# A change to a kernel

A Trainium2 kernel in raw Bass. Each change is traced through the code before it is run; then its result is given, and at the end why.

## The inputs

The reference program's inputs, by name, type and shape:

~~~text
x: float32 [3125, 128]
src: int32 [100000]
dst: int32 [100000]
edge_type_8: int32 [100000]
L0_gnn_W1: float32 [128, 128]
L0_gnn_b1: float32 [128]
L0_gnn_g1: float32 [128]
L0_gnn_beta1: float32 [128]
L0_gnn_W2: float32 [128, 128]
L0_gnn_b2: float32 [128]
L0_gnn_g2: float32 [128]
L0_gnn_beta2: float32 [128]
L0_gnn_W3: float32 [128, 128]
L0_gnn_b3: float32 [128]
L0_gnn_g3: float32 [128]
L0_gnn_beta3: float32 [128]
L1_gnn_W: float32 [128, 128]
L1_gnn_b: float32 [128]
L2_gnn_eps: float32 [1]
L2_gnn_W1: float32 [128, 128]
L2_gnn_b1: float32 [128]
L2_gnn_g1: float32 [128]
L2_gnn_beta1: float32 [128]
L2_gnn_W2: float32 [128, 128]
L2_gnn_b2: float32 [128]
L2_gnn_g2: float32 [128]
L2_gnn_beta2: float32 [128]
L3_gnn_W1: float32 [8, 128, 256]
L3_gnn_root1: float32 [128, 256]
L3_gnn_b1: float32 [256]
L3_gnn_W2: float32 [8, 256, 128]
L3_gnn_root2: float32 [256, 128]
L3_gnn_b2: float32 [128]
~~~

## The kernel

This version passes the check below. Parts that the changes do not touch are left out, as marked.

~~~python
from contextlib import ExitStack
import concourse.bass as bass
from concourse import mybir
ALU = mybir.AluOpType
ACT = mybir.ActivationFunctionType
AX = mybir.AxisListType
F32 = mybir.dt.float32
F16 = mybir.dt.float16
I32 = mybir.dt.int32
U32 = mybir.dt.uint32
P = 128
EPS = 1e-5
REL = 8
WA, WA_LOG2, GA = 8, 3, 2
WR, WR_LOG2 = 64, 6
REGS = 32
ACT_SHARE = (4, 9)
AHEAD = 4
FX = 1024.0
class Mark:
    def __init__(self, sem):
        self.sem, self.n = sem, 0
    def up(self, by=1):
        self.n += by
        return self.n
def turn_table(nb, solo):
    pieces, freed, at = [], [("act", 0)] * 6, {"act": 0, "dve": 0}
# ... lines 28 to 43 left out
def gnn_stack(nc, io, out):
    N, D = io["x"].shape
    E = io["src"].shape[0]
    NB = -(-N // P)
    NP = NB * P
    FULL = N // P
    TAILN = N - FULL * P
    T = -(-E // P)
    TB = -(-T // P)
    TFULL = (E // P) // P
    TROWS = E // P - TFULL * P
    TREST = E - (E // P) * P
    TLAST = T - TFULL * P
    JA = T + -(-N // WA) - 1
    JR = T + -(-N // WR) - 1
    H = io["L3_gnn_W1"].shape[2]
    HB = H // P
    CH = 512
    NCH = -(-NP // CH)
    chunk = [(c * CH, min(CH, NP - c * CH)) for c in range(NCH)]
    quads = [range(b, min(b + 4, NB)) for b in range(0, NB, 4)]
    NQ = len(quads)
    G = WR * REL // P
    GN = P // REL
    NW4 = NB * P // WR
    WPB = P // WR
    RR = REL + 1
    GB = WPB * G
    ctx = ExitStack()
    with ctx:
        def sem(name):
            return ctx.enter_context(nc.semaphore(name))
        def sb(name, shape, dt, where=None):
            return (where or ctx).enter_context(nc.sbuf_tensor(name, shape, dt))
        pair = [ctx.enter_context(nc.psum_tensor(f"banks{i}", [P, 2 * CH], F32)) for i in range(4)]
        bank = [pair[i // 2][:, i % 2 * CH:(i % 2 + 1) * CH] for i in range(8)]
        ident = sb("ident", [P, P], F32)
        ident16 = sb("ident16", [P, P], F16)
        ones16 = sb("ones16", [P, 1], F16)
# ... lines 83 to 95 left out
        scr_w = nc.dram_tensor("scr_windows", [1, JR], I32, kind="Internal").ap()
        scr_i = nc.dram_tensor("scr_index", [P, 2, JR], I32, kind="Internal").ap()
        scr_c = nc.dram_tensor("scr_code", [P, JR], F32, kind="Internal").ap()
        table1 = nc.dram_tensor("table1", [NP, 2 * D], F16, kind="Internal").ap()
        table2 = nc.dram_tensor("table2", [NP * REL, 2 * D], F16, kind="Internal").ap()
        ROW_NAMES = ["L0_gnn_b1", "L0_gnn_g1", "L0_gnn_beta1", "L0_gnn_b2", "L0_gnn_g2", "L0_gnn_beta2",
                     "L0_gnn_b3", "L0_gnn_g3", "L0_gnn_beta3", "L1_gnn_b", "L3_gnn_b2"]
        ROW = {name: rows[:, k, :] for k, name in enumerate(ROW_NAMES)}
        COL_NAMES = ["L2_gnn_b1", "L2_gnn_g1", "L2_gnn_beta1", "L2_gnn_b2", "L2_gnn_g2", "L2_gnn_beta2"]
        COL = {name: colp[:, k:k + 1] for k, name in enumerate(COL_NAMES)}
# ... lines 106 to 138 left out
        S_LO, S_HI, TYPE, D_LO, D_HI, TILE = 0, 1, 2, (3, 5), (4, 6), 7
        piece = carve([P, 8, TB, P // 2], F16)
        NPICK = 5
# ... lines 142 to 149 left out
        LG = 2 * GA
        NLO, NHI, NST = 4, 8, 2
        AHEAD_LO, AHEAD_HI = 2, 6
        NC = NB * WA * GA
        NG_LO = JA // LG
# ... lines 155 to 169 left out
        W_NAMES = ["L0_gnn_W1", "L0_gnn_W2", "L0_gnn_W3", "L1_gnn_W", "L2_gnn_W1", "L2_gnn_W2"]
        WT = {name: weights[:, k, :] for k, name in enumerate(W_NAMES)}
# ... lines 172 to 174 left out
        NG = 6
        NPAIR = 3
# ... lines 177 to 182 left out
        win = carve([1, JR], I32)
        place = carve([P, REL, P])
        inv = carve([P, NW4 * G])
        w1 = carve([P, RR * H])
# ... lines 187 to 189 left out
        ones_all = carve([P, P])
        parts = carve([P, 2, REL * 2, D // 2], F16)
        w1p = sb("w1p", [P, 2, RR, H], F16, rel)
        w2p = w1.bitcast(F16).rearrange("p (q h r d) -> p q h r d", q=2, h=HB, r=RR)
        rowT = w2.bitcast(F16).rearrange("p (s q r n) -> p s q r n", s=2, q=2, r=RR)
        hTp = sb("hTp", [P, 2, 2, HB, P], F16, rel)
        h32 = sb("h32", [P, HB, P], F32, rel)
# ... lines 197 to 203 left out
        sq1, sqr = zT[:, 0:RR * H], zT[:, RR * H:RR * H + HB * D]
        sq2 = w1p.rearrange("p q r o -> p (q r o)").bitcast(F32)[:, 0:HB * REL * D]
        sqb = h32[:, 0, 0:HB]
        root_out = znode
        PRODUCTS = ((1, 0), (0, 1), (0, 0))
        W2C = REL * D
        assert W2C == 2 * CH
        x_in, param_in, prev_in, plan_out, weight_in = (
# ... lines 212 to 216 left out
        PARAMS = 16 * (len(ROW_NAMES) + len(COL_NAMES) + HB + 1)
        const_set, cleared, own_dve, own_act, own_pool = (
            sem(n) for n in ("const_set", "cleared", "own_dve", "own_act", "own_pool"))
        ends_set, picked_abs, picked_hot, picked, sums_read, rows_set, planned = (
            sem(n) for n in ("ends_set", "picked_abs", "picked_hot", "picked", "sums_read", "rows_set", "planned"))
# ... lines 222 to 234 left out
        mlp_sum, mlp_out, mlp_scale, mlp_relu, mlp_turned, x_added = (
            sem(n) for n in ("mlp_sum", "mlp_out", "mlp_scale", "mlp_relu", "mlp_turned", "x_added"))
        rel_set, place_set, ones_set, sums_zero = (sem(n) for n in ("rel_set", "place_set", "ones_set", "sums_zero"))
        hot_set, scattered, accumulated = (sem(n) for n in ("hot_set", "scattered", "accumulated"))
        squared, square_sum, bound_set, bound_root, scale_set, w_high, w_low = (
# ... lines 240 to 246 left out
        PICKS = [(1, a0, min(CH, JR - a0)) for a0 in range(0, JR, CH)]
        NREL = len(PICKS)
        PICKS += [(0, a0, min(CH, JA - a0)) for a0 in range(0, JA, CH)]
        SUMS_OF = ({0: [S_LO], 1: [S_HI], 2: [D_LO[0], D_HI[0]], 3: [TILE]},
                   {0: [S_LO, S_HI], 1: [TYPE], 2: [D_LO[1], D_HI[1]], 3: [TILE]})
        def by_act(g):
            return g * ACT_SHARE[0] % ACT_SHARE[1] < ACT_SHARE[0]
# ... lines 254 to 257 left out
        TURNS = [turn_table(NB, 0), turn_table(NB, 18)]
        AGG = {"L0_1": 0, "L0_2": 1, "L0_3": 2, "L1": 3, "L2": 4}
        EVEN = -(-NCH // 2)
        ODD = NCH // 2
        def flip(v, n):
            return v[:, 0:n * P].rearrange("p (n q) -> p n q", q=P)
        def bcast(row, n):
            return row.unsqueeze(1).broadcast_to([P, n, D])
        def percol(col):
            return col.unsqueeze(2).broadcast_to([P, col.shape[1], D])
        SQUARES = []
        SQUARES.append(("W1", bank[6], [sq1[:, c:c + H] for c in range(0, RR * H, H)]))
# ... lines 270 to 274 left out
        NB_ODD, NB_EVEN = NB // 2, NB - NB // 2
        NORM_ACT_LAST = 2 * NB_ODD + 3 * NB_ODD
        NORM_DVE_LAST = 2 * NB_EVEN + NB + 3 * NB_EVEN
        block = ctx.enter_context(nc.Block())
        @block.sync
        def _(e):
# ... lines 281 to 305 left out
            e.dma_start(win[:, :], scr_w).then_inc(list_in, 16)
            e.dma_start(w1_r[:, 0:REL, :], io["L3_gnn_W1"].rearrange("r k o -> k r o")).then_inc(l3_in, 16)
            e.dma_start(w1_r[:, REL, :], io["L3_gnn_root1"]).then_inc(l3_in, 16)
            for h in range(HB):
                e.dma_start(w2_r[:, h, 0:REL, :],
                            io["L3_gnn_W2"][:, h * P:h * P + P, :].rearrange("r k o -> k r o")).then_inc(l3_in, 16)
            e.dma_start(w2_r[:, :, REL, :], io["L3_gnn_root2"].rearrange("(h k) o -> k h o", k=P)).then_inc(l3_in, 16)
            for i, quad in enumerate(quads):
                q0, q1 = quad[0], quad[-1] + 1
# ... lines 315 to 317 left out
            for nb in range(NB):
                s = nb % 2
                e.wait_ge(tab_low, 2 * nb + 2)
                e.dma_start(table2[nb * P * REL:(nb + 1) * P * REL, :].rearrange("(p r) f -> p (r f)", r=REL),
                            parts[:, s, :, :].rearrange("p r d -> p (r d)")).then_inc(table2_out[s], 16)
            n_dve, n_act = 0, 0
# ... lines 324 to 339 left out
        def _(e):
# ... lines 341 to 371 left out
                def count(b):
                    last = [p for p in pieces if p["i"] == b][-1]["row_done"]
                    e.wait_ge(back_act[t], last["act"])
                    if last["dve"]:
                        e.wait_ge(back_dve[t], last["dve"])
                    for h in range(NB):
                        m = e.matmul(bank[7][:, b:b + 1], adj[:, h, b * P:b * P + P], ones16[:, :],
                                     start=(h == 0), stop=(h == NB - 1))
                    if b == NB - 1:
                        m.then_inc(counted[t], 1)
# ... lines 382 to 415 left out
            def project(a, W):
                for i, quad in enumerate(quads):
                    if i % 2:
                        e.wait_ge(z_dve, ODD * a + i // 2 + 1)
                    else:
                        e.wait_ge(z_act, EVEN * a + i // 2 + 1)
                    for b in quad:
                        m = e.matmul(bank[i][:, b % 4 * P:b % 4 * P + P], zT[:, b * P:b * P + P], W, start=True, stop=True)
                    m.then_inc(projected, 1)
# ... lines 425 to 439 left out
            e.wait_ge(degree_read[1], 1)
            e.transpose(bank[7][:, 0:P], WT["L1_gnn_W"], ident[:, :]).then_inc(w_turned, 1)
            e.wait_ge(w_set, 1)
            project(3, weights[:, 6, :])
# ... lines 444 to 446 left out
            for layer in (1, 2):
                W = WT[f"L2_gnn_W{layer}"]
# ... lines 449 to 459 left out
            for b in range(NB):
                m = e.transpose(bank[b // 4 % 7][:, b % 4 * P:b % 4 * P + P], cur[:, b * P:b * P + P], ident[:, :])
                if b % 4 == 3 or b == NB - 1:
                    m.then_inc(mlp_turned, 1)
            def scatter(which):
                base = which * JR
                for j in range(JR):
                    s = j % NG
                    uses = which * (-(-(JR - s) // NG)) + j // NG + 1
                    e.wait_ge(gathered[s], 16 * uses)
                    e.wait_ge(hot_set, base + j + 1)
                    if j >= NPAIR:
                        e.wait_ge(accumulated, base + j - NPAIR + 1)
                    ps = pair[j % NPAIR]
                    for g in range(G):
                        for q, (a, b) in enumerate([(D, 2 * D + 1), (0, D)]):
                            m = e.matmul(ps[:, g * CH // 2:g * CH // 2 + b - a], hot[:, s, g * P:g * P + P],
                                         gath[:, s, a:b], start=(q == 0), stop=(q == 1), skip_group_check=True)
                    m.then_inc(scattered, 1)
                    if which == 0 and j >= REGS:
                        between(j - REGS)
            starts = [0, RR, 14, 16, 24]
            bits = {starts[i] + p: (i, p) for i, (_, _, pieces) in enumerate(SQUARES) for p in range(len(pieces))}
            def between(t):
                if t in bits:
                    i, p = bits[t]
                    _, to, pieces = SQUARES[i]
                    if t == 0:
                        e.wait_ge(squared, 4)
                        e.wait_ge(ones_set, 1)
                    if p == 0 and i >= 2:
                        e.wait_ge(bound_set, {2: 2, 3: 1, 4: 3}[i])
                    v = pieces[p]
                    e.matmul(to[:, 0:v.shape[1]], ones_all[:, :], v, start=(p == 0), stop=(p == len(pieces) - 1),
                             skip_group_check=True).then_inc(square_sum, 1)
            def turn_rows(nb):
                g0 = nb * GB
                for h in range(2):
                    e.wait_ge(row_scaled, nb + 1)
                    if nb:
                        e.wait_ge(row_low, 2 * (nb - 1) + h + 1)
                    for q in range(4):
                        m = e.transpose(bank[h][:, q * P:q * P + P], sums_g[:, g0 + 4 * h + q, 0:D], ident[:, :])
                    m.then_inc(row_turned, 1)
                if nb:
                    e.wait_ge(x_low, nb)
                e.transpose(bank[2][:, 0:P], xres[:, nb, :], ident[:, :]).then_inc(x_turned, 1)
            def hidden(nb):
                s = nb % 2
                e.wait_ge(row_low, 2 * nb + 2)
                e.wait_ge(x_low, nb + 1)
                if nb:
                    e.wait_ge(hid_relu, HB * nb)
                for o in range(HB):
                    for i, (wq, zq) in enumerate(PRODUCTS):
                        for r in range(RR):
                            m = e.matmul(bank[3][:, o * P:o * P + P], w1p[:, wq, r, o * P:o * P + P], rowT[:, s, zq, r, :],
                                         start=(i == 0 and r == 0), stop=(i == 2 and r == RR - 1), skip_group_check=True)
                m.then_inc(hid_sum, 1)
            def table_rows(nb):
                s = nb % 2
                e.wait_ge(hid_low, nb + 1)
                for y in range(2):
                    if nb:
                        e.wait_ge(tab_low, 2 * (nb - 1) + y + 1)
                    for i, (hq, wq) in enumerate(PRODUCTS):
                        for k in range(HB):
                            m = e.matmul(bank[4 + y][:, :], hTp[:, s, hq, k, :],
                                         w2p[:, wq, k, 4 * y:4 * y + 4, :].rearrange("p r d -> p (r d)"),
                                         start=(i == 0 and k == 0), stop=(i == 2 and k == HB - 1))
                    m.then_inc(tab_sum, 1)
                if nb:
                    e.wait_ge(root_read, nb)
                for i, (hq, wq) in enumerate(PRODUCTS):
                    for k in range(HB):
                        m = e.matmul(bank[6][:, 0:P], hTp[:, s, hq, k, :], w2p[:, wq, k, REL, :], start=(i == 0 and k == 0),
                                     stop=(i == 2 and k == HB - 1))
                m.then_inc(root_sum, 1)
            scatter(0)
            e.wait_ge(w_low, RR + HB * RR)
            turn_rows(0)
            turn_rows(1)
            hidden(0)
            for nb in range(NB):
                if nb + 1 < NB:
                    hidden(nb + 1)
                if nb + 2 < NB:
                    turn_rows(nb + 2)
                table_rows(nb)
            e.wait_ge(tab_low, 2 * NB)
            scatter(1)
            e.wait_ge(place_set, 1)
            for nb in range(NB):
                g0, c = nb * GB, nb % 4
                e.wait_ge(row_scaled, NB + nb + 1)
                if nb >= 4:
                    e.wait_ge(place_read, nb - 3)
                for q in range(GB):
                    m = e.matmul(bank[2 * c][:, 0:D], place[:, q, :], sums_g[:, g0 + q, 0:D], start=(q == 0),
                                 stop=(q == GB - 1))
                m.then_inc(placed, 1)
        @block.gpsimd
        def _(e):
            e.memset(ident[:, :], 0.0).then_inc(const_set, 1)
            e.wait_ge(const_set, 1)
            e.affine_select(out=ident[:, :], in_=ident[:, :], compare_op=ALU.not_equal, fill=1.0, base=0,
                            pattern=[[-1, P]], channel_multiplier=1).then_inc(const_set, 1)
            e.wait_ge(const_set, 2)
            e.tensor_copy(ident16[:, :], ident[:, :]).then_inc(const_set, 1)
            e.memset(ones_row[:, :], 1.0).then_inc(const_set, 1)
            e.memset(ones16[:, :], 1.0).then_inc(const_set, 1)
            e.iota(steps[:, :], pattern=[[1, JA]], base=0, channel_multiplier=0,
                   allow_small_or_imprecise_dtypes=True).then_inc(const_set, 1)
            e.iota(tcol[:, :], pattern=[[P, TB]], base=0, channel_multiplier=1,
                   allow_small_or_imprecise_dtypes=True).then_inc(const_set, 1)
            e.memset(flat[:, plan_end:free_end], 0.0).then_inc(rest_zero, 1)
            e.wait_ge(planned, 1)
            e.wait_ge(plan_out, 48 * NREL)
            e.memset(flat[:, cut:plan_end], 0.0).then_inc(plan_zero, 1)
            e.iota(iota[:, :], pattern=[[1, NC]], base=0, channel_multiplier=0,
                   allow_small_or_imprecise_dtypes=True).then_inc(iotas_set, 1)
            e.iota(minus_iota[:, :], pattern=[[-1, P]], base=0, channel_multiplier=0,
                   allow_small_or_imprecise_dtypes=True).then_inc(iotas_set, 1)
            e.wait_ge(iotas_set, 2)
            for g in pool_groups:
                if g >= NLO:
                    e.wait_ge(crossed, (g - NLO + 1) * LG)
                for k in range(LG):
                    j = g * LG + k
                    e.tensor_scalar(lo_hot[:, g % NLO, k, :], minus_iota[:, :], nlo[:, j:j + 1], None,
                                    ALU.is_equal).then_inc(low_pool, 1)
            e.wait_ge(x_top, 1)
            e.partition_all_reduce(small[:, 7:8], small[:, 6:7], P, bass.bass_isa.ReduceOp.max).then_inc(x_max, 1)
            e.wait_ge(summed, NCH * 5)
            e.memset(gath[:, :, :], 1.0).then_inc(rel_set, 1)
            e.iota(iota_r[:, :], pattern=[[1, G * P]], base=0, channel_multiplier=0,
                   allow_small_or_imprecise_dtypes=True).then_inc(rel_set, 1)
            e.memset(place[:, :, :], 1.0).then_inc(own_pool, 1)
            e.wait_ge(own_pool, 1)
            e.affine_select(out=place[:, :, :], in_=place[:, :, :], compare_op=ALU.is_ge, fill=0.0, base=0,
                            pattern=[[REL * GN, P // GN], [-REL, P]], channel_multiplier=1).then_inc(own_pool, 1)
            e.wait_ge(own_pool, 2)
            e.affine_select(out=place[:, :, :], in_=place[:, :, :], compare_op=ALU.is_ge, fill=0.0, base=REL - 1,
                            pattern=[[-REL * GN, P // GN], [REL, P]], channel_multiplier=-1).then_inc(place_set, 1)
            e.memset(ones_all[:, :], 1.0).then_inc(ones_set, 1)
            e.memset(sums[:, :, :, :], 0.0).then_inc(sums_zero, 1)
            def gather(which, table):
                base = which * JR
                for j in range(JR):
                    s = j % NG
                    if base + j >= NG:
                        e.wait_ge(scattered, base + j - NG + 1 if j >= NG else base)
                    e.indirect_dma_start(
                        gath[:, s, 0:2 * D], None, table,
                        bass.IndirectOffsetOnAxis(ap=index[:, which, j:j + 1].bitcast(U32), axis=0)).then_inc(gathered[s], 16)
            e.wait_ge(list_in, 48)
            e.wait_ge(rel_set, 2)
            e.wait_ge(table1_out, 16 * NQ)
            gather(0, table1)
            for nb in range(NB):
                e.wait_ge(row_turned, 2 * nb + 2)
                e.memset(sums_g[:, nb * GB:(nb + 1) * GB, :], 0.0).then_inc(sums_zero, 1)
            for s in range(2):
                e.wait_ge(table2_out[s], 16 * ((NB - s + 1) // 2))
            gather(1, table2)
        @block.scalar
        def _(e):
            for k, name in enumerate(ROW_NAMES):
                e.dma_start(rows[:, k, :],
                            io[name].rearrange("(a d) -> a d", a=1).broadcast_to([P, D])).then_inc(param_in, 16)
            for k, name in enumerate(COL_NAMES):
                e.dma_start(colp[:, k:k + 1], io[name].rearrange("(d a) -> d a", a=1)).then_inc(param_in, 16)
            for h in range(HB):
                e.dma_start(colp[:, 8 + h:9 + h],
                            io["L3_gnn_b1"][h * P:h * P + P].rearrange("(d a) -> d a", a=1)).then_inc(param_in, 16)
            e.dma_start(colp[:, 10:11],
                        io["L2_gnn_eps"].rearrange("(a d) -> a d", a=1).broadcast_to([P, 1])).then_inc(param_in, 16)
            dst2 = io["dst"][0:(E // P) * P].rearrange("(t e) -> t e", e=P)[:, P - 1:P]
            e.wait_ge(cleared, 4)
            e.dma_start(prev_i[1:P, 0:1], dst2[0:P - 1, :], allow_slow_non_contiguous=True).then_inc(prev_in, 16)
            for b in range(1, TB):
                n = min(P, T - b * P)
                e.dma_start(prev_i[0:n, b:b + 1], dst2[b * P - 1:b * P - 1 + n, :],
                            allow_slow_non_contiguous=True).then_inc(prev_in, 16)
            e.wait_ge(ends_set, 1)
            for c, (k, a0, n) in enumerate(PICKS):
# ... lines 646 to 651 left out
            def distances(g, k):
                i = turn_of[g]
                if k == 0 and i >= 2:
                    e.wait_ge(low_act, i - 1)
                j = g * LG + k
                e.activation(dist[:, i % 2, k * P:(k + 1) * P], iota[:, 0:P], ACT.Abs, bias=nlo[:, j:j + 1],
                             scale=1.0).then_inc(low_dist, 1)
            def low_hots(g):
                if g >= NLO:
                    e.wait_ge(crossed, (g - NLO + 1) * LG)
                e.wait_ge(low_dist, LG * (turn_of[g] + 1))
                e.activation(lo_hot[:, g % NLO, :, :].rearrange("p k i -> p (k i)"), dist[:, turn_of[g] % 2, :], ACT.Relu,
                             bias=1.0, scale=-1.0).then_inc(low_act, 1)
# ... lines 665 to 689 left out
            def turn(t):
                for k, p in enumerate(TURNS[t]):
                    i, j0, n = p["i"], p["j0"], p["n"]
                    if "act" in (p["a"], p["b"]):
                        e.wait_ge(turned[t], k + 1)
                    if p["a"] == "act":
                        e.activation(adj[:, j0:j0 + n, i * P:i * P + P], flip(bank[p["pa"]].bitcast(F16), n),
                                     ACT.Copy).then_inc(back_act[t], 1)
                    if p["b"] == "act":
                        e.activation(adj[:, i, j0 * P:(j0 + n) * P], bank[p["pb"]].bitcast(F16)[:, 0:n * P],
                                     ACT.Copy).then_inc(back_act[t], 1)
            def sqrt(n):
                e.wait_ge(var_set, roots.n + 1)
                e.activation(root[:, 1, 0:n], root[:, 0, 0:n], ACT.Sqrt).then_inc(root_set, 1)
                roots.up()
            def split_high(src, quad, scale):
                q0, q1 = quad[0], quad[-1] + 1
                e.activation(split[:, q0:q1, 0, :], src[:, q0:q1, :],
                             ACT.Copy if isinstance(scale, float) else ACT.Identity, scale=scale).then_inc(split_hi, 1)
                splits.up()
            def z_rows(a, unscale_):
                func = ACT.Copy if isinstance(unscale_, float) else ACT.Identity
                for c in range(0, NCH, 2):
                    c0, n = chunk[c]
                    e.wait_ge(summed, NCH * a + c + 1)
                    e.activation(zT[:, c0:c0 + n], bank[c][:, 0:n], func, scale=unscale_).then_inc(z_act, 1)
            def normalize(dst, src, quad):
                for b in quad:
                    if b % 2:
                        e.activation(dst[:, b, :], src[:, b, :], ACT.Identity, bias=nmr[:, b:b + 1],
                                     scale=rstd[:, b:b + 1]).then_inc(norm_act, 1)
                        normals.up()
# ... lines 722 to 735 left out
            def next_stream(which):
                sqrt(NB)
                e.wait_ge(normed, 4 + which)
                dves = 2 * NB_EVEN + NB + which * NB_EVEN
                for quad in quads:
                    normalize(xres, znode, quad)
                    dves += sum(b % 2 == 0 for b in quad)
                    e.wait_ge(norm_dve, dves)
                    e.wait_ge(norm_act, normals.n)
                    split_high(xres, quad, FX)
# ... lines 746 to 754 left out
            e.wait_ge(split_lo, NQ * 5)
            for layer in (1, 2):
                for c, (c0, n) in enumerate(chunk):
                    e.wait_ge(mlp_sum, NCH * (layer - 1) + c + 1)
                    e.activation(nxt[:, c0:c0 + n], bank[c][:, 0:n], ACT.Identity, bias=COL[f"L2_gnn_b{layer}"],
                                 scale=1.0).then_inc(mlp_out, 1)
                sqrt(1)
                e.wait_ge(mlp_scale, layer)
                half = 4 * CH
                e.wait_ge(mlp_out, NCH * layer)
                e.activation(nxt[:, 0:half], nxt[:, 0:half], ACT.Relu, bias=small[:, 8:9],
                             scale=small[:, 6:7]).then_inc(mlp_relu, 1)
                e.activation(nxt[:, half:NP], nxt[:, half:NP], ACT.Relu, bias=small[:, 8:9],
                             scale=small[:, 6:7]).then_inc(mlp_relu, 1)
                cur, nxt = nxt, cur
            sqrt(NB)
            e.wait_ge(normed, 6)
            dves = 4 * NB_EVEN + NB
            for quad in quads:
                normalize(xres, xres, quad)
                dves += sum(b % 2 == 0 for b in quad)
                e.wait_ge(norm_dve, dves)
                e.wait_ge(norm_act, normals.n)
                split_high(xres, quad, FX)
            e.wait_ge(l3_in, 16 * (3 + HB))
            e.wait_ge(table1_out, 16 * NQ)
            e.activation(sq1[:, :], w1[:, :], ACT.Square).then_inc(squared, 1)
            e.activation(sqb, colp[:, 8:8 + HB], ACT.Square).then_inc(squared, 1)
            e.activation(sqr.rearrange("p (h d) -> p h d", d=D), w2_r[:, :, REL, :], ACT.Square).then_inc(squared, 1)
            e.activation(sq2.rearrange("p (h c) -> p h c", h=HB), w2_r[:, :, 0:REL, :].rearrange("p h r d -> p h (r d)"),
                         ACT.Square).then_inc(squared, 1)
            e.wait_ge(bound_set, 6)
            e.activation(bound[:, 12:16], bound[:, 8:12], ACT.Sqrt).then_inc(bound_root, 1)
            e.wait_ge(scale_set, 1)
            e.activation(w1p[:, 0, :, :].rearrange("p r o -> p (r o)"), w1[:, :], ACT.Identity,
                         scale=scales[:, 0, 0:1]).then_inc(w_high, 1)
            e.wait_ge(w_low, RR)
            e.activation(w2p[:, 0, :, :, :], w2_r[:, :, :, :], ACT.Identity, scale=scales[:, 0, 2:3]).then_inc(w_high, 1)
            e.wait_ge(w_low, RR + HB * RR)
            def turn_rows(nb):
                s = nb % 2
                for h in range(2):
                    v = bank[h][:, :].rearrange("p (n r) -> p n r", r=REL)
                    hi = rowT[:, s, 0, 0:REL, h * 4 * GN:(h + 1) * 4 * GN].rearrange("p r n -> p n r")
                    e.wait_ge(row_turned, 2 * nb + h + 1)
                    if h == 0 and nb >= 2:
                        e.wait_ge(hid_sum, nb - 1)
                    e.activation(hi, v, ACT.Copy).then_inc(row_high, 1)
                e.wait_ge(x_turned, nb + 1)
                e.activation(rowT[:, s, 0, REL, :], bank[2][:, 0:P], ACT.Copy, scale=FX).then_inc(x_high, 1)
            def hidden(nb):
                s = nb % 2
                e.wait_ge(hid_sum, nb + 1)
                if nb:
                    e.wait_ge(hid_low, nb)
                for o in range(HB):
                    e.activation(h32[:, o, :], bank[3][:, o * P:o * P + P], ACT.Relu, bias=unscale[:, 4 + o:5 + o],
                                 scale=unscale[:, 0:1]).then_inc(hid_relu, 1)
                e.wait_ge(hid_relu, HB * (nb + 1))
                if nb >= 2:
                    e.wait_ge(root_sum, nb - 1)
                e.activation(hTp[:, s, 0, :, :], h32[:, :, :], ACT.Copy).then_inc(hid_high, 1)
            def table_rows(nb):
                s = nb % 2
                for y in range(2):
                    rows2 = parts[:, s, 8 * y:8 * y + 8, :].rearrange("p (r q) d -> p r q d", q=2)
                    e.wait_ge(tab_sum, 2 * nb + y + 1)
                    if nb >= 2 and y == 0:
                        e.wait_ge(table2_out[s], 16 * (nb // 2))
                    e.activation(rows2[:, :, 0, :], bank[4 + y].rearrange("p (r d) -> p r d", d=D), ACT.Identity,
                                 scale=unscale[:, 2:3]).then_inc(tab_high, 1)
            turn_rows(0)
            turn_rows(1)
            hidden(0)
            for nb in range(NB):
                if nb + 1 < NB:
                    hidden(nb + 1)
                if nb + 2 < NB:
                    turn_rows(nb + 2)
                table_rows(nb)
            sqrt(NB)
            e.wait_ge(normed, 7)
            for quad in quads:
                normalize(xres, znode, quad)
        @block.vector
        def _(e):
# ... lines 841 to 851 left out
            for i in range(3):
                e.wait_ge(tab_in[i], 48)
            tile3 = tcol[:, :].unsqueeze(2).broadcast_to([P, TB, P])
            e.tensor_copy(piece[:, TYPE, :, :], tab_i[:, 2, :, :]).then_inc(own_dve, 1)
            own.up()
            e.tensor_copy(piece[:, TILE, :, :], tile3).then_inc(own_dve, 1)
            own.up()
            def low_high(v, lo, hi):
                e.wait_ge(own_dve, own.n)
                e.tensor_scalar(v_i[:, 1, :, :], v, P - 1, None, ALU.bitwise_and).then_inc(own_dve, 1)
                a = own.up()
                e.wait_ge(own_dve, a)
                e.tensor_copy(piece[:, lo, :, :], v_i[:, 1, :, :]).then_inc(own_dve, 1)
                own.up()
                e.tensor_tensor(piece[:, hi, :, :], v, v_i[:, 1, :, :], ALU.subtract).then_inc(own_dve, 1)
                own.up()
            low_high(tab_i[:, 0, :, :], S_LO, S_HI)
            for k, lg, W in ((0, WA_LOG2, WA), (1, WR_LOG2, WR)):
                e.wait_ge(own_dve, own.n)
                e.tensor_scalar(tmp_i[:, :], tab_i[:, 1, :, P - 1], lg, None, ALU.logical_shift_right).then_inc(own_dve, 1)
# ... lines 872 to 878 left out
                e.wait_ge(own_dve, own.up())
                e.scalar_tensor_tensor(out=v_i[:, 0, :, :], in0=tile3, scalar=float(W), in1=tab_i[:, 1, :, :],
                                       op0=ALU.mult, op1=ALU.add).then_inc(own_dve, 1)
                own.up()
# ... lines 883 to 894 left out
            def expand(c):
                k, a0, n = PICKS[c]
                W = (WA, WR)[k]
                banks = bank[4 * (c % 2):4 * (c % 2) + 4]
                st = steps[:, a0:a0 + n]
                PLACE, GE, IN, WIN, X, Y = (exp_f[:, i, 0:n] for i in range(6))
                e.wait_ge(picked, TB * (c + 1))
                e.wait_ge(own_dve, own.n)
                e.scalar_tensor_tensor(out=PLACE, in0=st, scalar=-float(W), in1=banks[2][:, 0:n], op0=ALU.mult,
                                       op1=ALU.add).then_inc(own_dve, 1)
                at_place = own.up()
                e.scalar_tensor_tensor(out=WIN, in0=banks[3][:, 0:n], scalar=-1.0, in1=st, op0=ALU.mult,
                                       op1=ALU.add).then_inc(own_dve, 1)
                at_win = own.up()
                e.wait_ge(own_dve, at_place)
                e.tensor_scalar(GE, PLACE, 0.0, None, ALU.is_ge).then_inc(own_dve, 1)
                e.wait_ge(own_dve, own.up())
                e.scalar_tensor_tensor(out=IN, in0=PLACE, scalar=float(W), in1=GE, op0=ALU.is_lt,
                                       op1=ALU.mult).then_inc(own_dve, 1)
                at_in = own.up()
                if k == 0:
                    e.tensor_scalar(nlo[:, a0:a0 + n], banks[0][:, 0:n], -1.0, None, ALU.mult).then_inc(own_dve, 1)
                    own.up()
                    e.wait_ge(own_dve, at_in)
                    e.scalar_tensor_tensor(out=X, in0=banks[1][:, 0:n], scalar=float(WA * GA) / P, in1=PLACE, op0=ALU.mult,
                                           op1=ALU.add).then_inc(sums_read, 1)
                    two = WIN.rearrange("p (a b) -> p a b", b=GA)
                    e.wait_ge(own_dve, at_win)
                    e.tensor_tensor(Y.rearrange("p (a b) -> p a b", b=GA), two,
                                    two[:, :, 0:1].broadcast_to([P, n // GA, GA]), ALU.subtract).then_inc(own_dve, 1)
                    e.wait_ge(own_dve, own.up())
                    e.wait_ge(sums_read, c + 1)
                    e.scalar_tensor_tensor(out=X, in0=Y, scalar=float(WA), in1=X, op0=ALU.mult, op1=ALU.add).then_inc(own_dve, 1)
                    e.wait_ge(own_dve, own.up())
                    e.scalar_tensor_tensor(out=Y, in0=X, scalar=1.0, in1=IN, op0=ALU.add, op1=ALU.mult).then_inc(own_dve, 1)
                    e.wait_ge(own_dve, own.up())
                    e.tensor_scalar(code[:, a0:a0 + n], Y, -1.0, None, ALU.add).then_inc(own_dve, 1)
                    own.up()
                    w = e.tensor_scalar(wcol[:, a0 // GA:(a0 + n) // GA], WIN[0:1, 0:n:GA], float(WA), None, ALU.mult)
                    if c == len(PICKS) - 1:
                        w.then_inc(planned, 1)
                    else:
                        w.then_inc(own_dve, 1)
                        own.up()
                else:
                    if c:
                        e.wait_ge(plan_out, 48 * c)
                    e.tensor_copy(out_i[:, 0, 0:n], banks[0][:, 0:n]).then_inc(own_dve, 1)
                    own.up()
                    e.tensor_copy(Y, banks[1][:, 0:n]).then_inc(own_dve, 1)
                    at_y = own.up()
                    e.wait_ge(own_dve, at_in)
                    e.scalar_tensor_tensor(out=X, in0=PLACE, scalar=float(REL), in1=banks[1][:, 0:n], op0=ALU.mult,
                                           op1=ALU.add).then_inc(own_dve, 1)
                    at_x = own.up()
                    e.wait_ge(own_dve, at_y)
                    e.scalar_tensor_tensor(out=out_i[:, 1, 0:n], in0=banks[0][:, 0:n], scalar=float(REL), in1=Y,
                                           op0=ALU.mult, op1=ALU.add).then_inc(sums_read, 1)
                    e.wait_ge(own_dve, at_x)
                    e.scalar_tensor_tensor(out=GE, in0=X, scalar=1.0, in1=IN, op0=ALU.add, op1=ALU.mult).then_inc(own_dve, 1)
                    e.wait_ge(own_dve, own.up())
                    e.tensor_scalar(out_c[:, 0:n], GE, -1.0, None, ALU.add).then_inc(own_dve, 1)
                    own.up()
                    e.tensor_copy(wrow_i[:, 0:n], WIN[0:1, :]).then_inc(rows_set, 1)
            for c, (k, a0, n) in enumerate(PICKS):
                for b in range(TB):
                    np_ = c * TB + b
                    s = np_ % NPICK
                    e.wait_ge(picked_abs, np_ + 1)
                    e.tensor_scalar(pick[:, 2 * s + 1, 0:n], pick[:, 2 * s, 0:n], span[:, 2 * k + 1, b:b + 1], None,
                                    ALU.is_lt).then_inc(picked_hot, 1)
                    if b == NPICK - 1 and c:
                        expand(c - 1)
            expand(len(PICKS) - 1)
            e.wait_ge(planned, 1)
            e.wait_ge(plan_out, 48 * NREL)
            e.wait_ge(picked, TB * len(PICKS))
            e.memset(flat[:, 0:cut], 0.0).then_inc(plan_zero, 1)
            e.wait_ge(iotas_set, 1)
            def high_hot(j):
                if j < JA:
                    if j >= NHI:
                        e.wait_ge(crossed, j - NHI + 1)
                    e.tensor_scalar(hi_hot[:, j % NHI, :], iota[:, :], code[:, j:j + 1], None,
                                    ALU.is_equal).then_inc(high, 1)
            regs = [e.alloc_register(f"window{i}") for i in range(REGS)]
            def add(k):
                if k % REGS == 0:
                    n = min(REGS, JA // GA - k)
                    e.load(regs[0:n], wcol[0:1, k:k + n])
                e.wait_ge(staged, k // 2 + 1)
                if k:
                    e.wait_ge(added, k)
                else:
                    e.wait_ge(plan_zero, 2)
# ... lines 990 to 1010 left out
            def turn(t):
                for k, p in enumerate(TURNS[t]):
                    i, j0, n = p["i"], p["j0"], p["n"]
                    if "dve" in (p["a"], p["b"]):
                        e.wait_ge(turned[t], k + 1)
                    if p["a"] == "dve":
                        e.tensor_copy(adj[:, j0:j0 + n, i * P:i * P + P],
                                      flip(bank[p["pa"]].bitcast(F16), n)).then_inc(back_dve[t], 1)
                    if p["b"] == "dve":
                        e.tensor_copy(adj[:, i, j0 * P:(j0 + n) * P],
                                      bank[p["pb"]].bitcast(F16)[:, 0:n * P]).then_inc(back_dve[t], 1)
            def take_degrees(t):
                e.wait_ge(counted[t], 1)
                e.tensor_copy(deg[:, :], bank[7][:, 0:NB]).then_inc(degree_read[t], 1)
                e.wait_ge(degree_read[t], 1)
# ... lines 1026 to 1040 left out
            def stats_of(src, quad, at):
                for b in quad:
                    e.wait_ge(own_dve, at[b])
                    e.bn_stats(stats[:, b, :], src[:, b, :]).then_inc(own_dve, 1)
                    own.up()
                e.wait_ge(own_dve, own.n)
                for b in quad:
                    e.bn_aggr(mv[:, b, :], stats[:, b, :]).then_inc(own_dve, 1)
                    own.up()
            def norm_params():
                e.wait_ge(own_dve, own.n)
                rsqrt(rstd[:, :], mv[:, :, 1], EPS)
                e.scalar_tensor_tensor(out=nmr[:, :], in0=mv[:, :, 0], scalar=-1.0, in1=rstd[:, :], op0=ALU.mult,
                                       op1=ALU.mult).then_inc(normed, 1)
                e.wait_ge(normed, norms.up())
            def normalize(dst, src, quad, both=True):
                for b in quad:
                    if b % 2 and both:
                        normal_acts.up()
                    else:
                        e.tensor_scalar(dst[:, b, :], src[:, b, :], rstd[:, b:b + 1], nmr[:, b:b + 1], ALU.mult,
                                        ALU.add).then_inc(norm_dve, 1)
                        normals.up()
            def split_low(src, quad, scale):
                q0, q1 = quad[0], quad[-1] + 1
                e.wait_ge(split_hi, highs.up())
                e.scalar_tensor_tensor(out=split[:, q0:q1, 1, :], in0=src[:, q0:q1, :], scalar=scale,
                                       in1=split[:, q0:q1, 0, :], op0=ALU.mult, op1=ALU.subtract).then_inc(split_lo, 1)
                lows.up()
            def z_rows(a, unscale_):
                for c in range(1, NCH, 2):
                    c0, n = chunk[c]
                    e.wait_ge(summed, NCH * a + c + 1)
                    e.tensor_scalar(zT[:, c0:c0 + n], bank[c][:, 0:n], unscale_, None, ALU.mult).then_inc(z_dve, 1)
            def power_scale(k, top):
                e.wait_ge(own_dve, own.n)
                e.tensor_scalar(small[:, k:k + 1], top, 2.0 ** -100, 2.0 ** 110, ALU.max, ALU.min).then_inc(own_dve, 1)
                e.wait_ge(own_dve, own.up())
                e.tensor_scalar(smalli[:, 0:1], small[:, k:k + 1].bitcast(I32), 0x7F800000, None,
                                ALU.bitwise_and).then_inc(own_dve, 1)
                e.wait_ge(own_dve, own.up())
                e.tensor_scalar(small[:, k + 1:k + 2], smalli[:, 0:1].bitcast(F32), 2.0 ** -14, None,
                                ALU.mult).then_inc(own_dve, 1)
                e.wait_ge(own_dve, own.up())
                e.reciprocal(small[:, k:k + 1], small[:, k + 1:k + 2]).then_inc(own_dve, 1)
                own.up()
# ... lines 1087 to 1095 left out
            for layer in (1, 2):
# ... lines 1097 to 1100 left out
                e.wait_ge(own_dve, own.n)
                e.scalar_tensor_tensor(out=small[:, 10:11], in0=small[:, 8:9], scalar=float(D) ** 0.5, in1=small[:, 9:10],
                                       op0=ALU.mult, op1=ALU.add).then_inc(own_dve, 1)
                own.up()
# ... lines 1105 to 1146 left out
            def next_stream():
                norm_params()
                for quad in quads:
                    normalize(xres, znode, quad)
                    e.wait_ge(norm_act, normal_acts.n)
                    e.wait_ge(norm_dve, normals.n)
                    split_low(xres, quad, FX)
# ... lines 1154 to 1159 left out
            for i, quad in enumerate(quads):
# ... lines 1161 to 1169 left out
                stats_of(znode, quad, at)
            e.tensor_scalar(weights[:, 6, :], ident[:, :], colp[:, 10:11], FX, ALU.mult, ALU.mult).then_inc(eps_set, 1)
            next_stream()
            z_rows(4, 1.0 / FX)
# ... lines 1174 to 1206 left out
            def one_hot(which, j):
                s, base = j % NG, which * JR
                if base + j >= NG:
                    e.wait_ge(scattered, base + j - NG + 1 if j >= NG else base)
                e.tensor_scalar(hot[:, s, :], iota_r[:, :], code_r[:, j:j + 1], None, ALU.is_equal).then_inc(hot_set, 1)
            def relation_sums(which, factor):
                base = which * JR
                for j in range(AHEAD):
                    one_hot(which, j)
                for j in range(JR):
                    ps = pair[j % NPAIR]
                    if j % REGS == 0:
                        n = min(REGS, JR - j)
                        e.load(regs[0:n], win[0:1, j:j + n])
                    e.wait_ge(scattered, base + j + 1)
                    if j:
                        e.wait_ge(accumulated, base + j)
                    c = e.snap(regs[j % REGS], min_val=0, max_val=NW4 - 1)
                    a = sums[:, bass.ds(c, 1), :, :].rearrange("p o g d -> p (o g) d")
# ... lines 1226 to 1231 left out
                cnt = sums[:, :, :, D].rearrange("p w g -> p (w g)")
                e.wait_ge(accumulated, base + JR)
                e.tensor_scalar(inv[:, :], cnt, 1.0, None, ALU.max).then_inc(own_dve, 1)
                e.wait_ge(own_dve, own.up())
# ... lines 1236 to 1239 left out
            SUMMED = {}
# ... lines 1241 to 1244 left out
            def between(t):
# ... lines 1246 to 1251 left out
                elif t == 13:
                    e.wait_ge(bound_set, 2)
                    e.scalar_tensor_tensor(out=bound[:, 2:3], in0=bound[:, 8:9], scalar=float(RR * D), in1=bound[:, 1:2],
                                           op0=ALU.mult, op1=ALU.add).then_inc(own_dve, 1)
                    own.up()
# ... lines 1257 to 1297 left out
                elif t == 35:
                    e.wait_ge(own_dve, own.n)
                    e.reciprocal(scales[:, 0, :], scales[:, 1, :]).then_inc(scale_set, 1)
                elif t == 36:
                    e.wait_ge(scale_set, 1)
                    e.scalar_tensor_tensor(out=unscale[:, 0:1], in0=scales[:, 0, 1:2], scalar=1.0 / FX,
                                           in1=scales[:, 1, 0:1], op0=ALU.mult, op1=ALU.mult).then_inc(own_dve, 1)
                    own.up()
                elif t == 37:
                    e.tensor_tensor(unscale[:, 1:2], scales[:, 1, 1:2], scales[:, 1, 2:3], ALU.mult).then_inc(own_dve, 1)
                    own.up()
                elif t == 38:
                    e.wait_ge(own_dve, own.n)
                    e.tensor_tensor(unscale[:, 2:3], unscale[:, 1:2], scales[:, 0, 3:4], ALU.mult).then_inc(own_dve, 1)
                    own.up()
                elif t == 39:
                    e.tensor_scalar(unscale[:, 4:4 + HB], colp[:, 8:8 + HB], scales[:, 0, 1:2], None,
                                    ALU.mult).then_inc(own_dve, 1)
                    own.up()
                elif 41 <= t < 41 + RR:
                    r = t - 41
                    if r == 0:
                        e.wait_ge(w_high, 1)
                    e.scalar_tensor_tensor(out=w1p[:, 1, r, :], in0=w1_r[:, r, :], scalar=scales[:, 0, 0:1],
                                           in1=w1p[:, 0, r, :], op0=ALU.mult, op1=ALU.subtract).then_inc(w_low, 1)
                elif 42 + RR <= t < 42 + RR + HB * RR:
                    h, r = divmod(t - 42 - RR, RR)
                    if h == 0 and r == 0:
                        e.wait_ge(w_high, 2)
                    e.scalar_tensor_tensor(out=w2p[:, 1, h, r, :], in0=w2_r[:, h, r, :], scalar=scales[:, 0, 2:3],
                                           in1=w2p[:, 0, h, r, :], op0=ALU.mult, op1=ALU.subtract).then_inc(w_low, 1)
            def scale_rows(nb):
                g0 = nb * GB
                e.tensor_tensor(sums_g[:, g0:g0 + GB, 0:D], sums_g[:, g0:g0 + GB, 0:D],
                                inv[:, g0:g0 + GB].unsqueeze(2).broadcast_to([P, GB, D]), ALU.mult).then_inc(row_scaled, 1)
            e.wait_ge(sums_zero, 1)
            e.wait_ge(list_in, 48)
            e.wait_ge(rel_set, 2)
            relation_sums(0, 1.0)
            def turn_rows(nb):
                s = nb % 2
                for h in range(2):
                    v = bank[h][:, :].rearrange("p (n r) -> p n r", r=REL)
                    hi, lo = (rowT[:, s, q, 0:REL, h * 4 * GN:(h + 1) * 4 * GN].rearrange("p r n -> p n r") for q in range(2))
                    e.wait_ge(row_high, 2 * nb + h + 1)
                    e.tensor_tensor(lo, v, hi, ALU.subtract).then_inc(row_low, 1)
                e.wait_ge(x_high, nb + 1)
                e.scalar_tensor_tensor(out=rowT[:, s, 1, REL, :], in0=bank[2][:, 0:P], scalar=FX, in1=rowT[:, s, 0, REL, :],
                                       op0=ALU.mult, op1=ALU.subtract).then_inc(x_low, 1)
            def hidden(nb):
                s = nb % 2
                e.wait_ge(hid_high, nb + 1)
                e.tensor_tensor(hTp[:, s, 1, :, :], h32[:, :, :], hTp[:, s, 0, :, :], ALU.subtract).then_inc(hid_low, 1)
            def table_rows(nb):
                s = nb % 2
                for y in range(2):
                    rows2 = parts[:, s, 8 * y:8 * y + 8, :].rearrange("p (r q) d -> p r q d", q=2)
                    e.wait_ge(tab_high, 2 * nb + y + 1)
                    e.scalar_tensor_tensor(out=rows2[:, :, 1, :], in0=bank[4 + y].rearrange("p (r d) -> p r d", d=D),
                                           scalar=unscale[:, 2:3], in1=rows2[:, :, 0, :], op0=ALU.mult,
                                           op1=ALU.subtract).then_inc(tab_low, 1)
                e.wait_ge(root_sum, nb + 1)
                e.scalar_tensor_tensor(out=root_out[:, nb, :], in0=bank[6][:, 0:P], scalar=unscale[:, 1:2],
                                       in1=ROW["L3_gnn_b2"], op0=ALU.mult, op1=ALU.add).then_inc(root_read, 1)
            for nb in range(3):
                scale_rows(nb)
            turn_rows(0)
            turn_rows(1)
            hidden(0)
            for nb in range(NB):
                if nb + 1 < NB:
                    hidden(nb + 1)
                if nb + 2 < NB:
                    turn_rows(nb + 2)
                if nb + 3 < NB:
                    scale_rows(nb + 3)
                table_rows(nb)
            e.wait_ge(root_read, NB)
            e.tensor_tensor(root_out, root_out, xres[:, :, :], ALU.add).then_inc(root_ready, 1)
            e.wait_ge(sums_zero, 1 + NB)
            relation_sums(1, scales[:, 1, 3:4])
            e.wait_ge(root_ready, 1)
            scale_rows(0)
            scale_rows(1)
            for nb in range(NB):
                if nb + 2 < NB:
# ... lines 1384 to 1395 left out
_INS = ['x', 'src', 'dst', 'edge_type_8'] + [f"L0_gnn_{p}{i}" for i in (1, 2, 3) for p in ("W", "b", "g", "beta")] + \
# ... lines 1397 to 1399 left out
def kernel(**inputs):
# ... lines 1401 to 1406 left out
    for name in _INS:
        a = _np.ascontiguousarray(inputs[name])
        arrays[f"in_{name}_dram"] = a
        io[name] = nc.dram_tensor(f"in_{name}_dram", a.shape, _mybir.dt.from_np(a.dtype), kind="ExternalInput").ap()
    x = arrays["in_x_dram"]
    out = nc.dram_tensor("out_0_dram", x.shape, _mybir.dt.from_np(x.dtype), kind="ExternalOutput").ap()
# ... lines 1413 to 1416 left out
~~~

## The check

Each version is built for the chip and then run in the instruction-level simulator with its race detector on. The run must end, and the outputs must be finite and agree with the reference within bounds. A version can fail by a data race, a semaphore race, a deadlock, NaN or inf, wrong values, a read of memory that it has not written, or a refusal by the build. The simulator fills memory that was never written with NaN and refuses most reads of bytes that still belong to an earlier tile.

## Change 1, to the kernel above

~~~diff
--- before.py
+++ after.py
@@ -548,7 +548,7 @@
                 table_rows(nb)
             e.wait_ge(tab_low, 2 * NB)
             scatter(1)
-            e.wait_ge(place_set, 1)
+            e.wait_ge(place_set, WPB * P // WR)
             for nb in range(NB):
                 g0, c = nb * GB, nb % 4
                 e.wait_ge(row_scaled, NB + nb + 1)
@@ -594,13 +594,13 @@
             e.memset(gath[:, :, :], 1.0).then_inc(rel_set, 1)
             e.iota(iota_r[:, :], pattern=[[1, G * P]], base=0, channel_multiplier=0,
                    allow_small_or_imprecise_dtypes=True).then_inc(rel_set, 1)
-            e.memset(place[:, :, :], 1.0).then_inc(own_pool, 1)
+            e.memset(place[:, :, :], 0.0).then_inc(own_pool, 1)
             e.wait_ge(own_pool, 1)
-            e.affine_select(out=place[:, :, :], in_=place[:, :, :], compare_op=ALU.is_ge, fill=0.0, base=0,
-                            pattern=[[REL * GN, P // GN], [-REL, P]], channel_multiplier=1).then_inc(own_pool, 1)
-            e.wait_ge(own_pool, 2)
-            e.affine_select(out=place[:, :, :], in_=place[:, :, :], compare_op=ALU.is_ge, fill=0.0, base=REL - 1,
-                            pattern=[[-REL * GN, P // GN], [REL, P]], channel_multiplier=-1).then_inc(place_set, 1)
+            for a in range(0, P, WR):
+                for w in range(WPB):
+                    e.tensor_copy(place[a:a + WR, w * G:(w + 1) * G, w * WR:(w + 1) * WR],
+                                  ident[a:a + WR, a:a + WR].unsqueeze(1).broadcast_to([WR, G, WR])).then_inc(place_set, 1)
+                    e.wait_ge(place_set, a // WR * WPB + w + 1)
             e.memset(ones_all[:, :], 1.0).then_inc(ones_set, 1)
             e.memset(sums[:, :, :, :], 0.0).then_inc(sums_zero, 1)
             def gather(which, table):
@@ -794,8 +794,8 @@
             def turn_rows(nb):
                 s = nb % 2
                 for h in range(2):
-                    v = bank[h][:, :].rearrange("p (n r) -> p n r", r=REL)
-                    hi = rowT[:, s, 0, 0:REL, h * 4 * GN:(h + 1) * 4 * GN].rearrange("p r n -> p n r")
+                    v = bank[h][:, :].rearrange("p (r n) -> p r n", n=WR)
+                    hi = rowT[:, s, 0, 0:REL, h * WR:(h + 1) * WR]
                     e.wait_ge(row_turned, 2 * nb + h + 1)
                     if h == 0 and nb >= 2:
                         e.wait_ge(hid_sum, nb - 1)
@@ -944,7 +944,7 @@
                     e.tensor_copy(Y, banks[1][:, 0:n]).then_inc(own_dve, 1)
                     at_y = own.up()
                     e.wait_ge(own_dve, at_in)
-                    e.scalar_tensor_tensor(out=X, in0=PLACE, scalar=float(REL), in1=banks[1][:, 0:n], op0=ALU.mult,
+                    e.scalar_tensor_tensor(out=X, in0=banks[1][:, 0:n], scalar=float(WR), in1=PLACE, op0=ALU.mult,
                                            op1=ALU.add).then_inc(own_dve, 1)
                     at_x = own.up()
                     e.wait_ge(own_dve, at_y)
@@ -1337,8 +1337,8 @@
             def turn_rows(nb):
                 s = nb % 2
                 for h in range(2):
-                    v = bank[h][:, :].rearrange("p (n r) -> p n r", r=REL)
-                    hi, lo = (rowT[:, s, q, 0:REL, h * 4 * GN:(h + 1) * 4 * GN].rearrange("p r n -> p n r") for q in range(2))
+                    v = bank[h][:, :].rearrange("p (r n) -> p r n", n=WR)
+                    hi, lo = (rowT[:, s, q, 0:REL, h * WR:(h + 1) * WR] for q in range(2))
                     e.wait_ge(row_high, 2 * nb + h + 1)
                     e.tensor_tensor(lo, v, hi, ALU.subtract).then_inc(row_low, 1)
                 e.wait_ge(x_high, nb + 1)
~~~

### Trace

1. The hunks in the order of the diff:
 - Tensor queue: the wait on `place_set` goes from 1 to `WPB * P // WR`.
 - Pool queue: `place` is memset to 0.0 instead of 1.0. Two `affine_select` instructions give way to a loop of `tensor_copy` from `ident`, each raising `place_set`. `own_pool` now gets one increment.
 - Scalar `turn_rows`: the views `v` of `bank[0]`/`bank[1]` and `hi` of `rowT` change.
 - Vector `expand`, relation branch: X becomes `banks[1]*WR + PLACE` instead of `PLACE*REL + banks[1]`.
 - Vector `turn_rows`: `v`, `hi` and `lo` change as on the scalar queue.

2. Constants. `G = WR*REL//P` = 64*8/128 = 4. `WPB` = 2, `GB` = 8, `GN` = 16, `REL` = 8, `CH` = 512. The new wait value is 2*128//64 = 4.

3. The Pool loop, trip by trip. `range(0, 128, 64)` gives a = 0, 64, and w runs over 0, 1, so there are four copies.
 - a=0, w=0: wait `place_set` 0*2+0+1 = 1.
 - a=0, w=1: wait 2.
 - a=64, w=0: 64//64*2+0+1 = 3.
 - a=64, w=1: wait 4.
 Each wait equals the number of increments issued so far, and the tensor queue waits for 4. Could a different increment meet one of those waits? In the printed code `place_set` is raised only here, by one chained queue, so the four values have one meaning each.

4. Does the zero fill land before the copies? `e.memset(place[:, :, :], 0.0).then_inc(own_pool, 1)` is followed by `e.wait_ge(own_pool, 1)`. The Trainium skill's GPSIMD page states that consecutive Pool instructions do not form a barrier between the Q7 cores, so a semaphore wait is needed where cores cross. That wait is present, and each copy is waited for too. The removed `e.wait_ge(own_pool, 2)` went with the removed second increment. The Pool block is printed in full and has no other wait on `own_pool`.

5. The new read of `ident`. It is written by Pool's memset (const_set 1) and `affine_select` (const_set 2). Pool itself executes `e.wait_ge(const_set, 2)` before `ident16`, so both writes are complete. `ident` comes from `sb("ident", [P, P], F32)`, not from the reused carve region, so later phases do not cover it. The other users printed, the transposes and the `weights[:, 6, :]` product, only read it.

6. Operands of the copies. The output `place[a:a+64, 4w:4w+4, 64w:64w+64]` has shape [64, 4, 64]. The input `ident[a:a+64, a:a+64].unsqueeze(1).broadcast_to([64, 4, 64])` matches it, with step 0 in the middle dimension. Input and output start at the same partition, 0 or 64. Both lie in SBUF, so Pool may reach them. The last copy covers q 4..7 and n 64..127, inside [128, 8, 128]. The skipped rectangles, such as q 0..3 with n 64..127, hold the memset's zeros, so no byte of `place` stays unwritten. The result is `place[p, 4w+g, n] = 1` exactly where n = 64w + p%64.

7. The new slot code. X = type*64 + PLACE, with type 0..7 and PLACE 0..63 inside the window, gives 0..511. `iota_r` covers `G*P` = 512 values, so every code has a hot column. Code 0 is type 0, node 0; code 200 is type 3, node 8; code 511 is type 7, node 63. The map is one to one. Out-of-window entries still become (X+1)*0 - 1 = -1 through IN, which matches nothing.

8. Legality and order of the X instruction. `in0=banks[1][:, 0:n]` is PSUM and `in1=PLACE` is SBUF: one PSUM tensor input, within the limit the skill's PSUM page gives for VectorE. `e.wait_ge(own_dve, at_in)` covers PLACE, since `at_in` lies beyond `at_place`. `banks[1]` holds TYPE by `1: [TYPE]`, ready after `e.wait_ge(picked, TB * (c + 1))`. Could the bank be refilled under this read? The release `sums_read` still comes from the later `out_i[:, 1, 0:n]` instruction, and the position of the X read relative to it did not move.

9. Does anything depend on the old X? `out_i[:, 1, 0:n]` is `banks[0]*REL + Y`, the row of `table2` as node*8 + type. It takes Y and not X, so the table addressing keeps its own node-major order. `table2` is stored with `"(p r) f -> p (r f)", r=REL`, which agrees. X feeds only GE, then `out_c`, the slot code.

10. The scatter. `hot[:, s, g*P:g*P+P]` puts code c into g = c//128, partition c%128. Code 200 lands at g=1, partition 72: type 3 = 2*1 + 1 and node 8 = 72 - 64. In general the partition is (type%2)*64 + node and g = type//2. The sums for each window have shape [P, 4, d], as before. `add` and `relation_sums` are partly left out; the printed address `sums[:, bass.ds(c, 1), :, :]` depends on the window alone.

11. Counts. `cnt = sums[:, :, :, D].rearrange("p w g -> p (w g)")` and `scale_rows` multiply each slot by its own inverse count. That is independent of which pair a slot stands for, so the relation mean survives the permutation.

12. First-pass transposes. For block nb, half h, q: `sums_g[:, g0+4*h+q, 0:D]` goes to `bank[h][:, q*P:q*P+P]`. Column q*128 + (type%2)*64 + node equals type*64 + node. The new view `"p (r n) -> p r n", n=WR` splits 512 into r=8, n=64, exactly that. For code 200: column 200, r=3, n=8.

13. Targets. `hi = rowT[:, s, 0, 0:REL, h*64:(h+1)*64]` has shape [128, 8, 64], the shape of `v`. h=0 writes nodes 0..63 and h=1 nodes 64..127, the same bytes the old `h*4*GN` = 64h range covered. `hidden` reads `rowT[:, s, zq, r, :]` by relation and all 128 nodes, fully written with row REL from `x`. The Vector queue uses identical views for `hi` and `lo`, and the waits `row_turned`, `row_high`, `row_low` are unchanged. Banks 0 and 1 are touched in the same turns, with no new pairing of engines.

14. Second pass. `bank[2*c]` accumulates over q 0..7 `place[:, q, :]` against `sums_g[:, g0+q, 0:D]`. A slot (w, g, p) goes to output node 64w + p%64. Code 200 in window 1 of the block: q=5, p=72, output 64+8 = 72, the right node. Each node collects two partitions times four g, which is its eight relations.

15. Is there a mismatch between encoder and decoder left over? Three printed places decode the slot: the two `turn_rows` and `place`. All three moved to type-major. No remaining printed line uses `GN` for a slot.

16. Forecast: no fault found. The riskiest new access is Pool's copies of `ident` into `place` over the zero fill. It is closed by `e.wait_ge(own_pool, 1)` and the earlier `e.wait_ge(const_set, 2)`, and the tensor reader by its wait for 4. The remaining risk is a slot consumer in a left-out line. The version should pass.

Verdict before the run: it passes the check (chance of passing: 94 in 100).

### Result

The version passed the check. It also gave the right result on a Trainium2 chip.

## Why change 1 passed

A near version failed with a data race:

~~~text
RaceCondition: Serialization hazard (Pool instruction with Q7 core 0 writing SBUF partitions 64-79 then Pool instruction with Q7 core 4 writing SBUF partitions 64-79): the earlier instruction is Pool instruction #678 and engine Pool is only synchronized with Pool instructions through #674 when the current instruction issues; two Q7 cores both reading, or both writing, the same 16 SBUF partitions at the same time can corrupt data and hang the Pool engine (seen on trn2 hardware). Make the Pool engine wait for the earlier instruction's completion before it issues the current one.
Earlier instruction:
[cut]
~~~

From that version to this one:

~~~diff
--- before.py
+++ after.py
@@ -601,4 +601,5 @@
                     e.tensor_copy(place[a:a + WR, w * G:(w + 1) * G, w * WR:(w + 1) * WR],
                                   ident[a:a + WR, a:a + WR].unsqueeze(1).broadcast_to([WR, G, WR])).then_inc(place_set, 1)
+                    e.wait_ge(place_set, a // WR * WPB + w + 1)
             e.memset(ones_all[:, :], 1.0).then_inc(ones_set, 1)
             e.memset(sums[:, :, :, :], 0.0).then_inc(sums_zero, 1)
~~~

`place` is now filled by four copies, the last two of which start at partition 64, while the next Pool write, `e.memset(ones_all[:, :], 1.0)`, starts at partition 0. The settled rule is that Q7 cores count from the operand's start partition. Core 0 therefore writes partitions 64-79 in the `place[64:128, ...]` copies, and core 4 writes them in a 128-partition memset. The message adds that two cores writing the same 16 partitions must be ordered by a wait. The skill's GPSIMD page supports the rest: consecutive Pool instructions are no barrier between cores.

The near version lacked only `e.wait_ge(place_set, a // WR * WPB + w + 1)`. Its message names core 0 and then core 4 on partitions 64-79, with Pool synchronized only through #674 and the earlier instruction at #678. The likely pair is the last copy and the `ones_all` memset. With the line, the last trip waits for 64//64*2+1+1 = 4 before that memset issues. The opposite crossing, zero fill to copy, is held by `e.wait_ge(own_pool, 1)`.

The old kernel had no wait between the last `affine_select` and that memset. Both spanned 128 partitions from 0, so each core kept its own 16.

The values hold because code type*64 + node is decoded alike in both `turn_rows` and `place`.

The trace in hindsight. Steps 7, 10, 12 and 14 decided the values: code 200 goes to g=1, partition 72, column 200 and, in window 1, output node 72, all of which recount. Step 4 cited the right skill warning and noted that each copy is waited for, but named only the crossing from the zero fill to the copies. Step 3 counted the waits 1 to 4 without saying what they hold back on Pool. Step 16 credited `own_pool`, `const_set` and the tensor wait, leaving out the crossing from the last copy to `ones_all`, which the near run exposed. The pass and the chip run settle the doubt in step 16 about a slot consumer in left-out lines. Step 10 rested partly on the left-out part of `relation_sums`.

To carry over. When a Pool write over all 128 partitions is replaced by writes starting at a later partition, recount which Q7 core serves each 16 partitions, and look for a completion wait before the Pool instructions on either side that cover the same partitions from a different start.
